# A change to a kernel

A Trainium2 kernel in Tile. Each change is traced through the code before it is run; then its result is given, and at the end why.

## The inputs

From the reference program:

~~~python
kernel_name = 'mk_conv_preact_d2_conv_nhwc256_c4c22f'
~~~

The reference program's inputs, by name, type and shape:

~~~text
x: float32 [1, 128, 256, 256]
L0_conv_z: float32 [1, 256, 256, 128]
L0_conv_msa_mask: float32 [1, 128, 256]
L0_conv_ln_m_w: float32 [256]
L0_conv_ln_m_b: float32 [256]
L0_conv_ln_z_w: float32 [128]
L0_conv_ln_z_b: float32 [128]
L0_conv_Wq: float32 [256, 256]
L0_conv_Wk: float32 [256, 256]
L0_conv_Wv: float32 [256, 256]
L0_conv_Wb: float32 [8, 128]
L0_conv_Wg: float32 [256, 256]
L0_conv_bg: float32 [256]
L0_conv_Wo: float32 [256, 256]
L0_conv_bo: float32 [256]
L1_conv_w_in: float32 [768, 256]
L1_conv_b_in: float32 [768]
L1_conv_w_out: float32 [256, 256]
L1_conv_b_out: float32 [256]
~~~

## The kernel

This version passes the check below. Parts that the changes do not touch are left out, as marked.

~~~python
import math
from contextlib import ExitStack
import concourse.bass as bass
import concourse.tile as tile
from concourse import mybir
from concourse.masks import make_identity
from concourse._compat import with_exitstack
F32 = mybir.dt.float32
AF = mybir.ActivationFunctionType
ALU = mybir.AluOpType
AX = mybir.AxisListType
PSUM = bass.MemoryType.PSUM
DRAM = bass.MemoryType.DRAM
P = 128
NEG = -1e30
BIG = 3.0e38
def bcast(ap, axis, n):
    ap = ap.unsqueeze(axis)
    shape = list(ap.shape)
    shape[axis] = n
    return ap.broadcast_to(shape)
@with_exitstack
# ... lines 23 to 46 left out
):
    nc = tc.nc
    S, I, C = x.shape
    CZ = z.shape[2]
    H = wbT.shape[1]
    D0 = C // H
    H1, D1, BAND = 4, 64, 16
    G = 32
    GE = C // G
    NB = I // P
    KC = C // P
    NP = S // 2
    N2 = 2 * I
    assert (I, C, CZ, H, D0, NB, KC) == (256, 256, 128, 8, 32, 2, 2)
    QS = 1.0 / math.sqrt(D0)
    QS1 = 1.0 / math.sqrt(D1)
    const = ctx.enter_context(tc.tile_pool(name="const", bufs=1))
    dram = ctx.enter_context(tc.tile_pool(name="dram", bufs=1, space=DRAM))
    ident = const.tile([P, P], F32, name="ident")
    make_identity(nc, ident)
    ones = const.tile([P, P], F32, name="ones")
    nc.vector.memset(ones, 1.0)
    avg = const.tile([P, P], F32, name="avg")
    nc.vector.memset(avg, 1.0 / P)
    mhalf = const.tile([P, 64], F32, name="mhalf")
    nc.vector.memset(mhalf, -0.5)
    def load_chunks(src, n, name):
        t = const.tile([P, src.shape[0] // P, n], F32, name=name)
        nc.sync.dma_start(t, src.rearrange("(k p) n -> p k n", p=P))
        return t
    def load_col(src, name):
        t = const.tile([P, src.shape[0] // P], F32, name=name)
        nc.sync.dma_start(t, src.rearrange("(k p) -> p k", p=P))
        return t
    def load_row(src, name):
        n = src.shape[0]
        t = const.tile([P, n], F32, name=name)
        nc.sync.dma_start(t, src.unsqueeze(0).broadcast_to([P, n]))
        return t
    def gn_stats(src_tile, n, st, j):
        for g in range(G):
            nc.vector.bn_stats(st[:, g, j, :], src_tile[:, :, g * GE : (g + 1) * GE])
    def gn_merge(src_tile, n, run, j, pool):
# ... lines 90 to 92 left out
        st = pool.tile([P, G, 1, 6], F32, name="gst", tag="gst", bufs=2)
        d = pool.tile([P, G, 2], F32, name="gd", tag="gd", bufs=2)
        d2 = pool.tile([P, G, 2], F32, name="gd2", tag="gd2", bufs=2)
# ... lines 96 to 107 left out
    def gn_finish(st, nj, pool, psum, tag):
        mv = pool.tile([P, G, 2], F32, name=f"mv_{tag}", tag="gn_mv")
        for g in range(G):
            nc.vector.bn_aggr(mv[:, g, :], st[:, g, :, :].rearrange("p a b -> p (a b)"))
        mean_p = pool.tile([P, G], F32, name=f"mean_{tag}", tag="gn_a")
        nc.vector.tensor_copy(mean_p, mv[:, :, 0])
        ps = psum.tile([P, 512], F32, name=f"gps_{tag}", tag="mm")
        nc.tensor.matmul(ps[:, :G], avg, mean_p, start=True, stop=True)
        mu = pool.tile([P, G], F32, name=f"mu_{tag}", tag="gn_b")
        nc.vector.tensor_copy(mu, ps[:, :G])
        d = pool.tile([P, G], F32, name=f"d_{tag}", tag="gn_c")
# ... lines 119 to 121 left out
        ps2 = psum.tile([P, 512], F32, name=f"gps2_{tag}", tag="mm")
        nc.tensor.matmul(ps2[:, :G], avg, d, start=True, stop=True)
        rs = pool.tile([P, G], F32, name=f"rs_{tag}", tag="gn_d")
        nc.vector.tensor_scalar_add(rs, ps2[:, :G], 1e-5)
        nc.gpsimd.tensor_tensor(rs, rs, mhalf[:, :G], ALU.pow)
        M = const.tile([P, C], F32, name=f"M_{tag}")
        R = const.tile([P, C], F32, name=f"R_{tag}")
# ... lines 129 to 131 left out
    def gn_apply(dst, src, M, R):
        n = src.shape[1]
        nc.gpsimd.tensor_tensor(dst, src, bcast(M, 1, n), ALU.subtract)
        nc.gpsimd.tensor_tensor(dst, dst, bcast(R, 1, n), ALU.mult)
    def rows(ap, s0, n):
        return ap[s0 : s0 + n].rearrange("s (b p) c -> p (s b) c", p=P)
    GA = min(16, S)
    bias_sb = const.tile([P, NB, H, I], F32, name="bias_sb")
# ... lines 140 to 146 left out
    wb = const.tile([CZ, H], F32, name="wb")
# ... lines 148 to 157 left out
    mT = const.tile([P, NB, S], F32, name="mT")
    nc.sync.dma_start(mT, maskT.rearrange("(b p) s -> p b s", p=P))
    qb = const.tile([P, KC], F32, name="qb")
    kb = const.tile([P, KC], F32, name="kb")
    vb_r = const.tile([P, C], F32, name="vb_r")
    bz_r = const.tile([P, H], F32, name="bz_r")
    with tc.tile_pool(name="pre", bufs=2) as pre, tc.tile_pool(
        name="pre1", bufs=1
    ) as pre1, tc.tile_pool(name="pre_ps", bufs=2, space=PSUM) as pps:
        lnb_w = pre1.tile([P, KC, P], F32, name="lnb_w")
        for k in range(KC):
            nc.vector.tensor_scalar_mul(lnb_w[:, k, :], ones, lnb_c[:, k : k + 1])
        for w, dst in ((wq, qb), (wk, kb)):
            for m in range(KC):
                ps = pps.tile([P, 512], F32, name="b_ps", tag="mm")
# ... lines 173 to 179 left out
        ps = pps.tile([P, 512], F32, name="b_ps", tag="mm")
# ... lines 181 to 183 left out
        lzb_w = pre1.tile([P, P], F32, name="lzb_w")
        nc.vector.tensor_scalar_mul(lzb_w, ones, lzb_c)
        ps = pps.tile([P, 512], F32, name="b_ps", tag="mm")
# ... lines 187 to 198 left out
        st0 = pre1.tile([P, G, nga, 6], F32, name="st0")
        JB = 32
        zjobs = [(b, j) for b in range(NB) for j in range(0, I, JB)]
        def z_front(b, j0):
            zt = pre.tile([P, JB, CZ], F32, name="zt", tag="zt", bufs=3)
            nc.sync.dma_start(zt, z[b * P : (b + 1) * P, j0 : j0 + JB, :])
            st = pre.tile([P, JB, 6], F32, name="zst", tag="zst")
            for j in range(JB):
                nc.vector.bn_stats(st[:, j, :], zt[:, j, :])
            mu = pre.tile([P, JB], F32, name="zmu", tag="zmu")
            df = pre.tile([P, JB], F32, name="zdf", tag="zdf")
            var = pre.tile([P, JB], F32, name="zvar", tag="zvar")
# ... lines 211 to 218 left out
            rs = pre.tile([P, JB], F32, name="zrs", tag="zrs")
            nt = pre.tile([P, JB], F32, name="znt", tag="znt")
            nc.scalar.activation(rs, var, AF.Sqrt)
            nc.vector.reciprocal(rs, rs)
            nc.vector.tensor_mul(nt, rs, rs)
            nc.vector.tensor_mul(nt, nt, var)
# ... lines 225 to 227 left out
        def z_back(b, j0, zt, rs):
            ps_b = pps.tile([P, JB, H], F32, name="ps_b", tag="bias")
            def project(q, zT):
                for a in range(4):
                    nc.tensor.matmul(ps_b[:, q * 4 + a, :], zT[:, a, :], wb, start=True, stop=True)
            last = None
            for q in range(JB // 4):
                ps_t = pps.tile([P, 512], F32, name="ps_t", tag="zT", bufs=3)
                for a in range(4):
                    nc.tensor.transpose(ps_t[:, a * P : (a + 1) * P], zt[:, q * 4 + a, :], ident)
                zT = pre.tile([P, 4, P], F32, name="zT", tag="zT", bufs=3)
# ... lines 239 to 243 left out
            bt = pre.tile([P, JB, H], F32, name="bt", tag="bt")
# ... lines 245 to 250 left out
        for j in range(nga):
            xa = pre.tile([P, GA * NB, C], F32, name="xa", tag="xa")
# ... lines 253 to 261 left out
    GB = min(8, S)
    ngb = S // GB
    HS = 2
    x1 = [dram.tile([GB, I, C], F32, name=f"x1_{j}") for j in range(ngb)]
    st1 = const.tile([P, G, 1, 6], F32, name="st1")
    with tc.tile_pool(name="l0", bufs=2) as sb, tc.tile_pool(
        name="l0s", bufs=4
    ) as sm, tc.tile_pool(name="ps_mm", bufs=2, space=PSUM) as ps_mm, tc.tile_pool(
        name="ps_s", bufs=3, space=PSUM
    ) as ps_s, tc.tile_pool(name="ps_t", bufs=2, space=PSUM) as ps_t, tc.tile_pool(
        name="ps_o", bufs=1, space=PSUM
    ) as ps_o:
        def mm(name):
            return ps_mm.tile([P, 512], F32, name=name, tag="mm")
        def prep(p, d):
            s0 = 2 * p
            xt = sb.tile([P, 2 * NB, C], F32, name="xt", tag="xt")
            nc.sync.dma_start(xt, rows(x, s0, 2))
            mj = sb.tile([P, 2, I], F32, name="mj", tag="mj", bufs=1)
            nc.sync.dma_start(mj, mask[s0 : s0 + 2, :].unsqueeze(0).broadcast_to([P, 2, I]))
            xg = sb.tile([P, 2 * NB, C], F32, name="xg", tag="xg")
# ... lines 283 to 286 left out
            st = sm.tile([P, 2 * NB, 6], F32, name="lst", tag="lst")
            mv = sm.tile([P, 2 * NB, 2], F32, name="lmv", tag="lmv")
# ... lines 289 to 292 left out
            rs = sm.tile([P, 2 * NB], F32, name="lrs", tag="lrs")
# ... lines 294 to 296 left out
            xn = sb.tile([P, 2 * NB, C], F32, name="xn", tag="xn", bufs=1)
# ... lines 298 to 302 left out
            xgT = sb.tile([P, KC, N2], F32, name="xgT", tag="xgT", bufs=1)
            xnT = sb.tile([P, KC, N2], F32, name="xnT", tag="xnT")
# ... lines 305 to 311 left out
            qT = sb.tile([P, KC, N2], F32, name="qT", tag="qT")
            kT = sb.tile([P, KC, N2], F32, name="kT", tag="kT")
            gT = sb.tile([P, KC, N2], F32, name="gT", tag="gT")
# ... lines 315 to 328 left out
            v = sb.tile([P, 2, NB, C], F32, name="v", tag="v")
# ... lines 330 to 342 left out
            am = sb.tile([P, 2, NB, I], F32, name="am", tag="am")
# ... lines 344 to 351 left out
        def masked_bias(d, r, c):
            n = H // KC
            bm = sb.tile([P, NB, n, I], F32, name="bm", tag="bm")
            for b in range(NB):
                nc.gpsimd.tensor_tensor(
                    bm[:, b], bias_sb[:, b, c * n : (c + 1) * n, :], bcast(d["am"][:, r, b, :], 1, n), ALU.add
                )
            return bm
        def scores(d, r, hs, row):
            ps, es = {}, {}
            for h in hs:
                ps[h] = ps_s.tile([P, NB, I], F32, name="ps_sc", tag="s")
            for b in range(NB):
                for h in hs:
                    c, q = divmod(h, P // D0)
                    rs = slice(q * D0, (q + 1) * D0)
                    nc.tensor.matmul(
                        ps[h][:, b, :],
                        d["qT"][rs, c, r * I + b * P : r * I + (b + 1) * P],
                        d["kT"][rs, c, r * I : (r + 1) * I],
                        start=True, stop=True,
                    )
            for h in hs:
                q = h % (P // D0)
                t = sm.tile([P, NB, I], F32, name="t", tag="t", bufs=3)
                for b in range(NB):
                    nc.vector.tensor_tensor_reduce(
                        t[:, b, :], ps[h][:, b, :], row["bm"][:, b, q, :], -1.0, BIG, ALU.add, ALU.min,
                        row["nmx"][:, b, h : h + 1],
                    )
                es[h] = sm.tile([P, NB, I], F32, name="e", tag="e", bufs=3)
                for b in range(NB):
                    nc.scalar.activation(
                        es[h][:, b, :], t[:, b, :], AF.Exp, bias=row["nmx"][:, b, h : h + 1], scale=-1.0,
                        accum_out=row["sum"][:, b, h : h + 1],
                    )
            return es
        def values(h, e):
            ps = ps_t.tile([P, NB, I], F32, name="ps_pt", tag="t")
            for jc in range(NB):
                for b in range(NB):
                    nc.tensor.transpose(
                        ps[:, jc, b * P : (b + 1) * P], e[:, b, jc * P : (jc + 1) * P], ident
                    )
            eT = sm.tile([P, NB, I], F32, name="eT", tag="eT", bufs=4)
            if h % 2 == 0:
                nc.scalar.copy(eT, ps)
            else:
                nc.vector.tensor_copy(eT, ps)
            return eT
        def apply_values(d, r, h, row, eT):
            c, q = divmod(h, P // D0)
            for jc in range(NB):
                nc.tensor.matmul(
                    row["o"][q * D0 : (q + 1) * D0, c, :],
                    d["v"][:, r, jc, h * D0 : (h + 1) * D0],
                    eT[:, jc, :],
                    start=(jc == 0), stop=(jc == NB - 1),
                )
        def finish_row(d, r, row, xo):
            rc = sm.tile([P, NB, H], F32, name="rc", tag="rc")
            nc.vector.reciprocal(rc, row["sum"])
            re = sb.tile([P, NB, H, D0], F32, name="re", tag="re", bufs=1)
            for b in range(NB):
                nc.gpsimd.tensor_copy(re[:, b], bcast(rc[:, b, :], 2, D0))
            ps = mm("ps_r")
            rv = ps.rearrange("p (c i) -> p c i", c=KC)
            ref = re.rearrange("p b h d -> p b (h d)")
            for c in range(KC):
                for b in range(NB):
                    nc.tensor.transpose(
                        rv[:, c, b * P : (b + 1) * P], ref[:, b, c * P : (c + 1) * P], ident
                    )
            gr = sb.tile([P, KC, I], F32, name="gr", tag="gr", bufs=1)
            nc.vector.scalar_tensor_tensor(
                gr, d["gT"][:, :, r * I : (r + 1) * I], 1.0, rv, ALU.add, ALU.mult
            )
            oT = sb.tile([P, KC, I], F32, name="oT", tag="oT")
# ... lines 430 to 444 left out
        for p in range(NP):
# ... lines 446 to 450 left out
            def drain1():
                r_, h_, e_ = pend1.pop(0)
                pend2.append((r_, h_, values(h_, e_)))
            def drain2():
                r_, h_, eT_ = pend2.pop(0)
                if h_ == 0:
                    rws[r_]["o"] = ps_o.tile([P, KC, I], F32, name="ps_ov", tag="o")
                apply_values(d, r_, h_, rws[r_], eT_)
                if h_ == H - 1:
                    s = 2 * p + r_
                    finish_row(d, r_, rws[r_], xo[:, (s % GB) * NB : (s % GB + 1) * NB, :])
            if (2 * p) % GB == 0:
                xo = sb.tile([P, GB * NB, C], F32, name="xo", tag="xo")
            for r, h in work:
                if h == 0:
                    rws.append(
                        dict(
                            nmx=sm.tile([P, NB, H], F32, name="nmx", tag="nmx"),
                            sum=sm.tile([P, NB, H], F32, name="sum", tag="sum"),
# ... lines 470 to 493 left out
    W = P - BAND
    WM = I - 2 * W
    KM0, KM = W - BAND, WM + 2 * BAND
    bw = const.tile([W, 2, P], F32, name="bw")
    bmid = const.tile([WM, KM], F32, name="bmid")
    nc.gpsimd.memset(bw, 0.0)
    nc.gpsimd.memset(bmid, 0.0)
    def band(t, off, n):
        for sign in (1, -1):
            nc.gpsimd.affine_select(
                out=t, in_=t, compare_op=ALU.is_ge, fill=NEG,
                base=BAND + sign * off, pattern=[[sign, n]], channel_multiplier=-sign,
            )
# ... lines 507 to 509 left out
    with tc.tile_pool(name="l1", bufs=2) as sb, tc.tile_pool(
        name="l1s", bufs=4
    ) as sm, tc.tile_pool(name="ps1_mm", bufs=2, space=PSUM) as ps_mm, tc.tile_pool(
        name="ps1_s", bufs=3, space=PSUM
    ) as ps_s, tc.tile_pool(name="ps1_t", bufs=2, space=PSUM) as ps_t, tc.tile_pool(
        name="ps1_o", bufs=1, space=PSUM
    ) as ps_o:
        def mm1(name):
            return ps_mm.tile([P, 512], F32, name=name, tag="mm")
        def prep1(p, d):
            s0 = 2 * p
            xt = sb.tile([P, 2 * NB, C], F32, name="xt1", tag="xt", bufs=3)
            nc.sync.dma_start(xt, rows(x1[s0 // GB], s0 % GB, 2))
            xg = sb.tile([P, 2 * NB, C], F32, name="xg1", tag="xg")
# ... lines 524 to 527 left out
            xgT = sb.tile([P, KC, N2], F32, name="xgT1", tag="xgT")
# ... lines 529 to 534 left out
            qT = sb.tile([P, KC, N2], F32, name="qT1", tag="qT")
            kT = sb.tile([P, KC, N2], F32, name="kT1", tag="kT")
# ... lines 537 to 548 left out
            v = sb.tile([P, 2, NB, C], F32, name="v1", tag="v")
            vm = sb.tile([KM, 2, C], F32, name="vm1", tag="vm")
# ... lines 551 to 575 left out
        def scores1(d, r, c):
            e = sm.tile([W, 2, 2, P], F32, name="e1", tag="e", bufs=3)
            em = sm.tile([WM, 2, KM], F32, name="em1", tag="em", bufs=3)
            nmx = sm.tile([W, 2, 2], F32, name="nmx1", tag="nmx")
            nmm = sm.tile([WM, 2], F32, name="nmm1", tag="nmm")
            sm_w = sm.tile([W, 2, 2], F32, name="sum1", tag="sum")
            sm_m = sm.tile([WM, 2], F32, name="summ1", tag="summ")
            wins = ((0, W, 0, P, 0), (I - W, W, I - P, P, P), (W, WM, KM0, KM, 2 * P))
            pss = [ps_s.tile([P, 512], F32, name="ps_sc1", tag="s") for _ in range(2)]
# ... lines 585 to 593 left out
            for q, ps in enumerate(pss):
                t = sm.tile([W, 2, P], F32, name="t1", tag="t", bufs=3)
                tm = sm.tile([WM, KM], F32, name="tm1", tag="tm", bufs=3)
# ... lines 597 to 612 left out
            rw = sm.tile([W, 2, 2], F32, name="rw1", tag="rw")
            rm = sm.tile([WM, 2], F32, name="rm1", tag="rm")
            nc.vector.reciprocal(rw, sm_w)
            nc.vector.reciprocal(rm, sm_m)
            nc.gpsimd.tensor_tensor(
                e.rearrange("p q w j -> p (q w) j"), e.rearrange("p q w j -> p (q w) j"),
# ... lines 619 to 622 left out
        def values1(e, em):
            ps = ps_t.tile([P, 512], F32, name="ps_pt1", tag="t")
# ... lines 625 to 630 left out
            eT = sm.tile([P, 2, 2, W], F32, name="eT1", tag="eT", bufs=4)
            emT = sm.tile([KM, 2, WM], F32, name="emT1", tag="emT", bufs=4)
# ... lines 633 to 635 left out
        def apply1(d, r, c, o, eT, emT):
            for q in range(2):
                hs = slice((2 * c + q) * D1, (2 * c + q + 1) * D1)
                oq = o[q * D1 : (q + 1) * D1, c, :]
                for w in range(2):
                    q0 = 0 if w == 0 else I - W
                    nc.tensor.matmul(oq[:, q0 : q0 + W], d["v"][:, r, w, hs], eT[:, q, w, :], start=True, stop=True)
                nc.tensor.matmul(oq[:, W : W + WM], d["vm"][:, r, hs], emT[:, q, :], start=True, stop=True)
        def finish1(d, r, o, yo):
            oT = sb.tile([P, KC, I], F32, name="oT1", tag="oT")
# ... lines 646 to 660 left out
        for p in range(NP):
            nxt = {}
            ahead = prep1(p + 1, nxt) if p + 1 < NP else iter(())
            yo = sb.tile([P, 2 * NB, C], F32, name="yo", tag="yo")
            pend1, pend2, os = [], [], {}
            def step1():
                r_, c_, e_ = pend1.pop(0)
                pend2.append((r_, c_, values1(*e_)))
            def step2():
                r_, c_, eT_ = pend2.pop(0)
                if c_ == 0:
                    os[r_] = ps_o.tile([P, KC, I], F32, name="ps_o1", tag="o")
                apply1(d, r_, c_, os[r_], *eT_)
                if c_ == KC - 1:
                    finish1(d, r_, os[r_], yo)
# ... lines 676 to 718 left out
):
    nc = tc.nc
    S, I, C = x.shape
    CZ = z.shape[2]
    H = wbT.shape[1]
    D0 = C // H
    H1, D1, BAND = 4, 64, 16
    G = 32
    GE = C // G
    NB = I // P
    KC = C // P
    NP = S // 2
    N2 = 2 * I
    assert (I, C, CZ, H, D0, NB, KC) == (256, 256, 128, 8, 32, 2, 2)
    QS = 1.0 / math.sqrt(D0)
    QS1 = 1.0 / math.sqrt(D1)
    const = ctx.enter_context(tc.tile_pool(name="const", bufs=1))
    dram = ctx.enter_context(tc.tile_pool(name="dram", bufs=1, space=DRAM))
    ident = const.tile([P, P], F32, name="ident")
    make_identity(nc, ident)
    ones = const.tile([P, P], F32, name="ones")
    nc.vector.memset(ones, 1.0)
    avg = const.tile([P, P], F32, name="avg")
    nc.vector.memset(avg, 1.0 / P)
    mhalf = const.tile([P, 64], F32, name="mhalf")
    nc.vector.memset(mhalf, -0.5)
    def load_chunks(src, n, name):
        t = const.tile([P, src.shape[0] // P, n], F32, name=name)
        nc.sync.dma_start(t, src.rearrange("(k p) n -> p k n", p=P))
        return t
    def load_col(src, name):
        t = const.tile([P, src.shape[0] // P], F32, name=name)
        nc.sync.dma_start(t, src.rearrange("(k p) -> p k", p=P))
        return t
    def load_row(src, name):
        n = src.shape[0]
        t = const.tile([P, n], F32, name=name)
        nc.sync.dma_start(t, src.unsqueeze(0).broadcast_to([P, n]))
        return t
    def gn_stats(src_tile, n, st, j):
        for g in range(G):
            nc.vector.bn_stats(st[:, g, j, :], src_tile[:, :, g * GE : (g + 1) * GE])
    def gn_merge(src_tile, n, run, j, pool):
# ... lines 762 to 764 left out
        st = pool.tile([P, G, 1, 6], F32, name="gst", tag="gst", bufs=2)
        d = pool.tile([P, G, 2], F32, name="gd", tag="gd", bufs=2)
        d2 = pool.tile([P, G, 2], F32, name="gd2", tag="gd2", bufs=2)
# ... lines 768 to 779 left out
    def gn_finish(st, nj, pool, psum, tag):
        mv = pool.tile([P, G, 2], F32, name=f"mv_{tag}", tag="gn_mv")
        for g in range(G):
            nc.vector.bn_aggr(mv[:, g, :], st[:, g, :, :].rearrange("p a b -> p (a b)"))
        mean_p = pool.tile([P, G], F32, name=f"mean_{tag}", tag="gn_a")
        nc.vector.tensor_copy(mean_p, mv[:, :, 0])
        ps = psum.tile([P, 512], F32, name=f"gps_{tag}", tag="mm")
        nc.tensor.matmul(ps[:, :G], avg, mean_p, start=True, stop=True)
        mu = pool.tile([P, G], F32, name=f"mu_{tag}", tag="gn_b")
        nc.vector.tensor_copy(mu, ps[:, :G])
        d = pool.tile([P, G], F32, name=f"d_{tag}", tag="gn_c")
# ... lines 791 to 793 left out
        ps2 = psum.tile([P, 512], F32, name=f"gps2_{tag}", tag="mm")
        nc.tensor.matmul(ps2[:, :G], avg, d, start=True, stop=True)
        rs = pool.tile([P, G], F32, name=f"rs_{tag}", tag="gn_d")
        nc.vector.tensor_scalar_add(rs, ps2[:, :G], 1e-5)
        nc.gpsimd.tensor_tensor(rs, rs, mhalf[:, :G], ALU.pow)
        M = const.tile([P, C], F32, name=f"M_{tag}")
        R = const.tile([P, C], F32, name=f"R_{tag}")
# ... lines 801 to 803 left out
    def gn_apply(dst, src, M, R):
        n = src.shape[1]
        nc.gpsimd.tensor_tensor(dst, src, bcast(M, 1, n), ALU.subtract)
        nc.gpsimd.tensor_tensor(dst, dst, bcast(R, 1, n), ALU.mult)
    def rows(ap, s0, n):
        return ap[s0 : s0 + n].rearrange("s (b p) c -> p (s b) c", p=P)
    GA = min(16, S)
    eb = const.tile([P, H, NB, I], F32, name="eb")
# ... lines 812 to 817 left out
    w_out = const.tile([P, KC, C], F32, name="w_out")
# ... lines 819 to 822 left out
    wb = const.tile([CZ, H], F32, name="wb")
# ... lines 824 to 833 left out
    qb = const.tile([P, KC], F32, name="qb")
    kb = const.tile([P, KC], F32, name="kb")
    vb_r = const.tile([P, C], F32, name="vb_r")
    bz_r = const.tile([P, H], F32, name="bz_r")
    ok = const.tile([P, 4], F32, name="ok")
    nc.vector.memset(ok, 1.0)
    def check(src, lo, hi, col, pool):
        n, m = src.shape
        a = pool.tile([n, m], F32, name="chk", tag="chk", bufs=1)
        nc.vector.tensor_scalar(a, src, lo, None, ALU.is_gt)
        nc.vector.scalar_tensor_tensor(a, src, hi, a, ALU.is_lt, ALU.mult)
        nc.vector.tensor_reduce(ok[:n, col : col + 1], a, AX.X, ALU.min)
    def group_pairs(src, g):
        return src[:, :, g * GE : (g + 2) * GE].rearrange("p n (h e) -> p n e h", h=2)
    def finish_moments(run, n, pool, psum, tag):
        ps = psum.tile([P, 512], F32, name=f"gps_{tag}", tag="mm")
        mean_p = pool.tile([P, G], F32, name=f"mean_{tag}", tag="gn_a")
        nc.vector.tensor_copy(mean_p, run[:, :, 1])
        nc.tensor.matmul(ps[:, :G], avg, mean_p, start=True, stop=True)
        mu = pool.tile([P, G], F32, name=f"mu_{tag}", tag="gn_b")
        nc.vector.tensor_copy(mu, ps[:, :G])
        d = pool.tile([P, G], F32, name=f"d_{tag}", tag="gn_c")
# ... lines 856 to 858 left out
        ps2 = psum.tile([P, 512], F32, name=f"gps2_{tag}", tag="mm")
        nc.tensor.matmul(ps2[:, :G], avg, d, start=True, stop=True)
        rs = pool.tile([P, G], F32, name=f"rs_{tag}", tag="gn_d")
        nc.vector.tensor_scalar_add(rs, ps2[:, :G], 1e-5)
        nc.gpsimd.tensor_tensor(rs, rs, mhalf[:, :G], ALU.pow)
        M = const.tile([P, C], F32, name=f"M_{tag}")
        R = const.tile([P, C], F32, name=f"R_{tag}")
# ... lines 866 to 868 left out
    with tc.tile_pool(name="pre", bufs=2) as pre, tc.tile_pool(
        name="pre1", bufs=1
    ) as pre1, tc.tile_pool(name="pre_ps", bufs=2, space=PSUM) as pps:
        lnb_w = pre1.tile([P, KC, P], F32, name="lnb_w")
        for k in range(KC):
            nc.vector.tensor_scalar_mul(lnb_w[:, k, :], ones, lnb_c[:, k : k + 1])
        for w, dst in ((wq, qb), (wk, kb)):
            for m in range(KC):
                ps = pps.tile([P, 512], F32, name="b_ps", tag="mm")
# ... lines 878 to 884 left out
        ps = pps.tile([P, 512], F32, name="b_ps", tag="mm")
# ... lines 886 to 888 left out
        lzb_w = pre1.tile([P, P], F32, name="lzb_w")
        nc.vector.tensor_scalar_mul(lzb_w, ones, lzb_c)
        ps = pps.tile([P, 512], F32, name="b_ps", tag="mm")
# ... lines 892 to 902 left out
        ps = pps.tile([P, 512], F32, name="b_ps", tag="mm")
# ... lines 904 to 906 left out
        st0 = pre1.tile([P, nga, G, 3], F32, name="st0")
        IB, IS = 32, 64
        zjobs = [(b, i) for b in range(NB) for i in range(0, I, IB)]
        wbz = pre1.tile([P, 4, 4, H], F32, name="wbz")
# ... lines 911 to 913 left out
        def z_front(b, i0):
            nonlocal zrs
            zt = pre.tile([P, IB, CZ], F32, name="zt", tag="zt", bufs=3)
            nc.sync.dma_start(zt, z[i0 : i0 + IB, b * P : (b + 1) * P, :].rearrange("i p c -> p i c"))
            st = pre.tile([P, IB, 3], F32, name="zst", tag="zst")
# ... lines 919 to 924 left out
            if at == 0:
                zrs = pre.tile([P, IS], F32, name="zrs", tag="zrs", bufs=3)
# ... lines 927 to 930 left out
        def z_back(b, i0, zt, rs):
            nonlocal ps_b
            at = i0 % IS
            if at == 0:
                ps_b = pps.tile([P, 512], F32, name="ps_b", tag="bias", bufs=1)
            for j in range(at // 16, (at + IB) // 16):
                zTs = []
                for g in range(4):
                    ps_t = pps.tile([P, 512], F32, name="ps_t", tag="zT", bufs=3)
# ... lines 940 to 942 left out
                    zT = pre.tile([P, 512], F32, name="zT", tag="zT", bufs=10)
# ... lines 944 to 952 left out
            bT = pre.tile([P, 512], F32, name="bT", tag="bT")
            nc.scalar.copy(bT, ps_b)
            ps_k = pps.tile([P, 4, 4, 4, H], F32, name="ps_k", tag="keys", bufs=1)
# ... lines 956 to 959 left out
            bt = pre.tile([P, IS, H], F32, name="bt", tag="bt")
# ... lines 961 to 971 left out
        def x_block(j):
            xa = pre.tile([P, GA * NB, C], F32, name="xa", tag="xa")
            nc.sync.dma_start(xa, rows(x, j * GA, GA))
            for g in range(0, G, 2):
                nc.vector.bn_stats(st0[:, j, g : g + 2, :].rearrange("p g f -> p (g f)"), group_pairs(xa, g))
        def x_moments():
            each = GA * NB * GE
            run = pre1.tile([P, G, 3], F32, name="run0")
            d = pre1.tile([P, nga, G], F32, name="run0_d")
            nc.vector.tensor_reduce(run[:, :, 1], st0[:, :, :, 1].rearrange("p j g -> p g j"), AX.X, ALU.add)
            nc.vector.tensor_scalar_mul(run[:, :, 1], run[:, :, 1], 1.0 / nga)
            nc.vector.tensor_tensor(d, st0[:, :, :, 1], bcast(run[:, :, 1], 1, nga), ALU.subtract)
            nc.vector.scalar_tensor_tensor(d, d, float(each), d, ALU.mult, ALU.mult)
            nc.vector.tensor_tensor(d, d, st0[:, :, :, 2], ALU.add)
            nc.vector.tensor_reduce(run[:, :, 2], d.rearrange("p j g -> p g j"), AX.X, ALU.add)
            return finish_moments(run, nga * each, pre1, pps, "l0")
        behind, nx = None, 0
        for n, job in enumerate(zjobs):
            front = z_front(*job)
            if behind is not None:
                z_back(*behind)
            behind = (*job, *front)
            if nx < nga and nx * 12 <= n * nga:
                x_block(nx)
                nx += 1
                if nx == nga:
                    M0, R0 = x_moments()
        assert nx == nga
        z_back(*behind)
    GB = min(8, S)
    HQ = P // D0
    NT = 2 * NB
    x1 = [dram.tile([GB, I, C], F32, name=f"x1_{j}") for j in range(S // GB)]
    rsum = dram.tile([NP, HQ, 2, KC, I], F32, name="rsum")
    st1 = const.tile([P, G, 3], F32, name="st1")
    with tc.tile_pool(name="l0", bufs=2) as sb, tc.tile_pool(
        name="l0s", bufs=4
    ) as sm, tc.tile_pool(name="ps_mm", bufs=2, space=PSUM) as ps_mm, tc.tile_pool(
        name="ps_s", bufs=2, space=PSUM
    ) as ps_s, tc.tile_pool(name="ps_o", bufs=2, space=PSUM) as ps_o:
        def mm(name):
            return ps_mm.tile([P, 512], F32, name=name, tag="mm")
        class Pair:
            def __init__(self, p):
                self.p = p
                self.xt = sb.tile([P, NT, C], F32, name="xt", tag="xt", bufs=5)
                nc.sync.dma_start(self.xt, rows(x, 2 * p, 2))
            def centre(self):
                self.xg = sb.tile([P, NT, C], F32, name="xg", tag="xg", bufs=3)
                nc.gpsimd.tensor_tensor(self.xg, self.xt, bcast(M0, 1, NT), ALU.subtract)
            def scale(self):
                nc.gpsimd.tensor_tensor(self.xg, self.xg, bcast(R0, 1, NT), ALU.mult)
            def residual(self):
                nc.gpsimd.tensor_tensor(self.xt, self.xt, bcast(bo_r, 1, NT), ALU.add)
            def moments(self):
                st = sm.tile([P, NT, 6], F32, name="lst", tag="lst")
                self.mv = sm.tile([P, NT, 2], F32, name="lmv", tag="lmv")
                for t in range(NT):
                    nc.vector.bn_stats(st[:, t, :], self.xg[:, t, :])
                for t in range(NT):
                    nc.vector.bn_aggr(self.mv[:, t, :], st[:, t, :])
                self.rs = sm.tile([P, NT], F32, name="lrs", tag="lrs")
                nc.vector.tensor_scalar_add(self.rs, self.mv[:, :, 1], 1e-5)
            def root(self):
                nc.gpsimd.tensor_tensor(self.rs, self.rs, mhalf[:, :NT], ALU.pow)
            def norm(self, r):
                if r == 0:
                    self.xn = sb.tile([P, NT, C], F32, name="xn", tag="xn")
                for t in range(r * NB, (r + 1) * NB):
                    nc.vector.tensor_scalar(
                        self.xn[:, t, :], self.xg[:, t, :], self.mv[:, t, 0:1], self.rs[:, t : t + 1],
                        ALU.subtract, ALU.mult,
                    )
            def turn(self, src, name):
                dst = sb.tile([P, KC, N2], F32, name=name, tag=name)
                for k in range(KC):
                    ps = mm("ps_x")
                    for t in range(NT):
                        nc.tensor.transpose(ps[:, t * P : (t + 1) * P], src[:, t, k * P : (k + 1) * P], ident)
                    nc.scalar.copy(dst[:, k, :], ps)
                return dst
            def turn_g(self):
                self.xgT = self.turn(self.xg, "xgT")
            def turn_n(self):
                self.xnT = self.turn(self.xn, "xnT")
            def project(self, which, m):
                w, src, b, fn, sc = {
                    "gT": (wg, "xgT", bg_c, AF.Tanh, 0.5),
                    "qT": (wq, "xnT", qb, AF.Identity, 1.0),
                    "kT": (wk, "xnT", kb, AF.Identity, 1.0),
                }[which]
                if m == 0:
                    setattr(self, which, sb.tile([P, KC, N2], F32, name=which, tag=which, bufs=3 if which == "gT" else 2))
                ps = mm("ps_p")
                for k in range(KC):
                    nc.tensor.matmul(
                        ps, w[:, k, m * P : (m + 1) * P], getattr(self, src)[:, k, :],
                        start=(k == 0), stop=(k == KC - 1),
                    )
                nc.scalar.activation(
                    getattr(self, which)[:, m, :], ps, fn, bias=b[:, m : m + 1], scale=sc
                )
            def values(self, r):
                if r == 0:
                    self.v = sb.tile([P, 2, NB, C], F32, name="v", tag="v")
                self.ps_v = mm("ps_v")
                for b in range(NB):
                    t = r * NB + b
                    for k in range(KC):
                        nc.tensor.matmul(
                            self.ps_v[:, b * C : (b + 1) * C], self.xnT[:, k, t * P : (t + 1) * P], wv[:, k, :],
                            start=(k == 0), stop=(k == KC - 1),
                        )
            def keep_values(self, r):
                nc.vector.tensor_tensor(
                    self.v[:, r, :, :], self.ps_v.rearrange("p (b c) -> p b c", b=NB),
                    bcast(vb_r, 1, NB), ALU.add,
                )
            def scores(self, r, c):
                self.pss = [ps_s.tile([P, 2, NB, I], F32, name="ps_sc", tag="s") for _ in range(2)]
                for b in range(NB):
                    for q in range(HQ):
                        rs = slice(q * D0, (q + 1) * D0)
                        nc.tensor.matmul(
                            self.pss[q // 2][:, q % 2, b, :],
                            self.kT[rs, c, r * I + b * P : r * I + (b + 1) * P],
                            self.qT[rs, c, r * I : (r + 1) * I],
                            start=True, stop=True,
                        )
                self.es = []
                for a in range(2):
                    e = sm.tile([P, 2, NB, I], F32, name="e", tag=f"e{a}", bufs=2)
                    nc.scalar.activation(e, self.pss[a], AF.Exp)
                    self.es.append(e)
                return self.es
            def add_bias(self, r, c, es):
                for a in range(2):
                    h = c * HQ + 2 * a
                    eng = nc.vector if a == 0 else nc.gpsimd
                    eng.tensor_tensor(es[a], es[a], eb[:, h : h + 2], ALU.mult)
            def apply(self, r, c, es):
                o = ps_o.tile([P, 2, I], F32, name="ps_ov", tag="o")
                for what in range(2):
                    for b in range(NB):
                        for q in range(HQ):
                            h = c * HQ + q
                            w = self.v[:, r, b, h * D0 : (h + 1) * D0] if what == 0 else ones[:, :D0]
                            nc.tensor.matmul(
                                o[q * D0 : (q + 1) * D0, what, :], w, es[q // 2][:, q % 2, b, :],
                                start=(b == 0), stop=(b == NB - 1),
                            )
                self.o = o
            def gate(self, r, c):
                if (r, c) == (0, 0):
                    self.rv = sb.tile([P, 2, KC, I], F32, name="rv", tag="rv")
                if c == 0:
                    self.oT = sb.tile([P, KC, I], F32, name="oT", tag="oT")
                o = self.o
                nc.vector.reciprocal(self.rv[:, r, c, :], o[:, 1, :])
                gr = sm.tile([P, I], F32, name="gr", tag="gr", bufs=2)
                nc.vector.scalar_tensor_tensor(
                    gr, self.gT[:, c, r * I : (r + 1) * I], 1.0, self.rv[:, r, c, :], ALU.add, ALU.mult
                )
                nc.vector.tensor_tensor(self.oT[:, c, :], o[:, 0, :], gr, ALU.mult)
                if (r, c) == (1, KC - 1):
                    nc.sync.dma_start(
                        rsum[self.p].rearrange("q r c i -> q (r c i)"),
                        self.rv[0:P:D0].rearrange("q r c i -> q (r c i)"),
                    )
            def out_row(self, r):
                nonlocal xo
                s = 2 * self.p + r
                if s % GB == 0:
                    xo = sb.tile([P, GB * NB, C], F32, name="xo", tag="xo")
                self.ps_y = mm("ps_y")
                for b in range(NB):
                    for k in range(KC):
                        nc.tensor.matmul(
                            self.ps_y[:, b * C : (b + 1) * C], self.oT[:, k, b * P : (b + 1) * P], wo[:, k, :],
                            start=(k == 0), stop=(k == KC - 1),
                        )
            def keep_row(self, r):
                s = 2 * self.p + r
                nc.vector.tensor_tensor(
                    xo[:, (s % GB) * NB : (s % GB + 1) * NB, :], self.ps_y.rearrange("p (b c) -> p b c", b=NB),
                    self.xt[:, r * NB : (r + 1) * NB, :], ALU.add,
                )
                if (s + 1) % GB == 0:
                    j = s // GB
                    nc.sync.dma_start(x1[j].rearrange("s (b p) c -> p (s b) c", p=P), xo)
                    moments_of(xo, j)
        xo = None
        later = []
        def moments_of(src, j):
            new = st1 if j == 0 else sm.tile([P, G, 3], F32, name="gst", tag="gst", bufs=2)
            for g in range(0, G, 2):
                later.append(lambda g=g: nc.vector.bn_stats(
                    new[:, g : g + 2, :].rearrange("p g f -> p (g f)"), group_pairs(src, g)))
            if j == 0:
                return
            d = sm.tile([P, G], F32, name="gd", tag="gd", bufs=2)
            d2 = sm.tile([P, G], F32, name="gd2", tag="gd2", bufs=2)
            each = float(GB * NB * GE)
            def merge():
                nc.vector.tensor_sub(d, new[:, :, 1], st1[:, :, 1])
                nc.vector.scalar_tensor_tensor(d2, d, each * j / (j + 1), d, ALU.mult, ALU.mult)
                nc.vector.tensor_add(d2, d2, new[:, :, 2])
                nc.vector.tensor_add(st1[:, :, 2], st1[:, :, 2], d2)
                nc.vector.scalar_tensor_tensor(
                    st1[:, :, 1], d, 1.0 / (j + 1), st1[:, :, 1], ALU.mult, ALU.add
                )
            later.append(merge)
        def some(n):
            for _ in range(min(n, len(later))):
                later.pop(0)()
        def nothing(*_):
            pass
        class Nobody:
            def __getattr__(self, name):
                return nothing
        def pair(p):
            return Pair(p) if p < NP else Nobody()
        now, nxt, nn = pair(0), pair(1), pair(2)
        for d in (now, nxt):
            d.centre()
            d.scale()
            d.residual()
            d.moments()
            d.root()
            for r in range(2):
                d.norm(r)
        now.turn_g()
        now.turn_n()
        for which in ("gT", "qT", "kT"):
            for m in range(KC):
                now.project(which, m)
        for r in range(2):
            now.values(r)
            now.keep_values(r)
        with tc.manual_schedule():
            was, es = Nobody(), None
            for p in range(NP):
                nn3 = pair(p + 3)
                e = now.scores(0, 0)
                nn.centre()
                now.add_bias(0, 0, e)
                was.apply(1, 1, es)
                was.gate(1, 1)
                nxt.turn_g()
                nxt.project("gT", 0)
                nxt.project("gT", 1)
                some(2)
                es = e
                e = now.scores(0, 1)
                nn.scale()
                now.add_bias(0, 1, e)
                now.apply(0, 0, es)
                was.out_row(1)
                was.keep_row(1)
                now.gate(0, 0)
                nxt.turn_n()
                nxt.project("qT", 0)
                some(1)
                es = e
                e = now.scores(1, 0)
                now.add_bias(1, 0, e)
                nn.moments()
                nn.root()
                now.apply(0, 1, es)
                now.gate(0, 1)
                nxt.values(0)
                nxt.keep_values(0)
                nxt.project("kT", 0)
                nxt.values(1)
                nxt.keep_values(1)
                es = e
                e = now.scores(1, 1)
                nn.residual()
                now.add_bias(1, 1, e)
                now.apply(1, 0, es)
                now.out_row(0)
                now.gate(1, 0)
                now.keep_row(0)
                nn.norm(0)
                nn.norm(1)
                nxt.project("kT", 1)
                nxt.project("qT", 1)
                some(2)
                es = e
                was, now, nxt, nn = now, nxt, nn, nn3
            was.apply(1, 1, es)
            was.gate(1, 1)
            was.out_row(1)
            was.keep_row(1)
            some(len(later))
        M1, R1 = finish_moments(st1, S * NB * GE, sb, ps_mm, "l1")
    W = P + BAND
    bw = const.tile([P, NB, W], F32, name="bw")
    nc.gpsimd.memset(bw, 1.0)
    for b in range(NB):
        off = b * (I - W) - b * P
        for sign in (1, -1):
            nc.gpsimd.affine_select(
                out=bw[:, b, :], in_=bw[:, b, :], compare_op=ALU.is_ge, fill=0.0,
                base=BAND + sign * off, pattern=[[sign, W]], channel_multiplier=-sign,
            )
    DH = P // H1
    rsum1 = dram.tile([NP, H1, 2, I], F32, name="rsum1")
    with tc.tile_pool(name="l1", bufs=2) as sb, tc.tile_pool(
        name="l1s", bufs=4
    ) as sm, tc.tile_pool(name="ps1_mm", bufs=2, space=PSUM) as ps_mm, tc.tile_pool(
        name="ps1_s", bufs=2, space=PSUM
    ) as ps_s, tc.tile_pool(name="ps1_o", bufs=1, space=PSUM) as ps_o:
        def mm1(name):
            return ps_mm.tile([P, 512], F32, name=name, tag="mm")
        nM1 = const.tile([P, KC], F32, name="nM1")
        R1c = const.tile([P, KC], F32, name="R1c")
        for k in range(KC):
            ps = mm1("ps_mr")
            for n, src in enumerate((M1, R1)):
                nc.tensor.transpose(ps[:, n * P : (n + 1) * P], src[:, k * P : (k + 1) * P], ident)
            nc.vector.tensor_scalar_mul(nM1[:, k : k + 1], ps[:, 0:1], -1.0)
            nc.vector.tensor_copy(R1c[:, k : k + 1], ps[:, P : P + 1])
            nc.vector.tensor_scalar_mul(w_in[:, k, :], w_in[:, k, :], R1c[:, k : k + 1])
        def prep1(p, d):
            s0 = 2 * p
            xt = sb.tile([P, 2 * NB, C], F32, name="xt1", tag="xt", bufs=3)
            nc.sync.dma_start(xt, rows(x1[s0 // GB], s0 % GB, 2))
            xb = sb.tile([P, 2 * NB, C], F32, name="xb1", tag="xb", bufs=3)
            nc.gpsimd.tensor_tensor(xb, xt, bcast(bout_r, 1, 2 * NB), ALU.add)
            d["xb"] = xb
            xgT = sb.tile([P, KC, N2], F32, name="xgT1", tag="xgT")
            for k in range(KC):
                ps = mm1("ps_x1")
                for t in range(2 * NB):
                    nc.tensor.transpose(ps[:, t * P : (t + 1) * P], xt[:, t, k * P : (k + 1) * P], ident)
                nc.scalar.activation(xgT[:, k, :], ps, AF.Identity, bias=nM1[:, k : k + 1])
            yield
            qT = sb.tile([P, KC, N2], F32, name="qT1", tag="qT")
            kT = sb.tile([P, KC, N2], F32, name="kT1", tag="kT")
            for n, dst in ((0, qT), (1, kT)):
                for m in range(KC):
                    ps = mm1("ps_p1")
                    for k in range(KC):
                        nc.tensor.matmul(
                            ps, w_in[:, k, n * C + m * P : n * C + (m + 1) * P], xgT[:, k, :],
                            start=(k == 0), stop=(k == KC - 1),
                        )
                    nc.scalar.activation(
                        dst[:, m, :], ps, AF.Identity, bias=bin_c[:, n * KC + m : n * KC + m + 1]
                    )
                    yield
            v = sb.tile([P, 2, NB, C], F32, name="v1", tag="v")
            for r in range(2):
                ps = mm1("ps_v1")
                for b in range(NB):
                    t = r * NB + b
                    for k in range(KC):
                        nc.tensor.matmul(
                            ps[:, b * C : (b + 1) * C], xgT[:, k, t * P : (t + 1) * P], w_in[:, k, 2 * C : 3 * C],
                            start=(k == 0), stop=(k == KC - 1),
                        )
                nc.vector.tensor_tensor(
                    v[:, r, :, :], ps.rearrange("p (b c) -> p b c", b=NB), bcast(bv1_r, 1, NB), ALU.add
                )
                yield
            d.update(qT=qT, kT=kT, v=v)
        def q0(b):
            return b * (I - W)
        def scores1(d, r):
            es = []
            for c in range(KC):
                ps = ps_s.tile([P, 2, 512], F32, name="ps_sc1", tag="s")
                for b in range(NB):
                    for q in range(2):
                        rs = slice(q * D1, (q + 1) * D1)
                        nc.tensor.matmul(
                            ps[:, q, b * W : (b + 1) * W],
                            d["kT"][rs, c, r * I + b * P : r * I + (b + 1) * P],
                            d["qT"][rs, c, r * I + q0(b) : r * I + q0(b) + W],
                            start=True, stop=True,
                        )
                e = sm.tile([P, 2, NB * W], F32, name="e1", tag=f"e{c}", bufs=3)
                nc.scalar.activation(e, ps[:, :, : NB * W], AF.Exp)
                nc.gpsimd.tensor_tensor(e, e, bcast(bw.rearrange("p b w -> p (b w)"), 1, 2), ALU.mult)
                es.append(e)
            return es
        def apply1(d, r, es):
            o = ps_o.tile([P, 2, I], F32, name="ps_o1", tag="o")
            su = ps_o.tile([P, I], F32, name="ps_su1", tag="su")
            for a in range(3):
                for b in range(NB):
                    for h in range(H1):
                        at = slice(h * DH, (h + 1) * DH)
                        to = o[at, a, q0(b) : q0(b) + W] if a < 2 else su[at, q0(b) : q0(b) + W]
                        w = d["v"][:, r, b, h * D1 + a * DH : h * D1 + (a + 1) * DH] if a < 2 else ones[:, :DH]
                        nc.tensor.matmul(
                            to, w, es[h // 2][:, h % 2, b * W : (b + 1) * W],
                            start=(b == 0), stop=(b == NB - 1), skip_group_check=True,
                        )
            rv = d["rv"]
            nc.vector.reciprocal(rv[:, r, :], su)
            oT = sb.tile([P, 2, I], F32, name="oT1", tag="oT", bufs=3)
            nc.vector.tensor_tensor(oT, o, bcast(rv[:, r, :], 1, 2), ALU.mult)
            return oT
        def finish1(d, r, oT, yo):
            ps = mm1("ps_y1")
            for b in range(NB):
                for k in range(KC):
                    nc.tensor.matmul(
                        ps[:, b * C : (b + 1) * C], oT[:, k, b * P : (b + 1) * P], w_out[:, k, :],
                        start=(k == 0), stop=(k == KC - 1),
                    )
            nc.vector.tensor_tensor(
                yo[:, r * NB : (r + 1) * NB, :], ps.rearrange("p (b c) -> p b c", b=NB),
                d["xb"][:, r * NB : (r + 1) * NB, :], ALU.add,
            )
        todo1, ends1 = [], []
        def back1():
            d_, r_, es_ = todo1.pop(0)
            ends1.append((d_, r_, apply1(d_, r_, es_)))
        def end_row1():
            d_, r_, oT_ = ends1.pop(0)
            if r_ == 0:
                d_["yo"] = sb.tile([P, 2 * NB, C], F32, name="yo", tag="yo")
            finish1(d_, r_, oT_, d_["yo"])
            if r_ == 1:
                p_ = d_["p"]
                nc.sync.dma_start(rows(out, 2 * p_, 2), d_["yo"])
                nc.sync.dma_start(
                    rsum1[p_].rearrange("q r i -> q (r i)"), d_["rv"][0:P:DH].rearrange("q r i -> q (r i)")
                )
        d = {}
        for _ in prep1(0, d):
            pass
        for p in range(NP):
            nxt = {}
            ahead = prep1(p + 1, nxt) if p + 1 < NP else iter(())
            d.update(p=p, rv=sb.tile([P, 2, I], F32, name="rv1", tag="rv", bufs=3))
# ... lines 1411 to 1428 left out
    with tc.tile_pool(name="chk", bufs=1) as ck, tc.tile_pool(name="chk_ps", bufs=1, space=PSUM) as cps:
        check(eb.rearrange("p h b i -> p (h b i)"), math.exp(-20.0), math.exp(20.0), 0, ck)
        for j, src in enumerate((rsum.rearrange("n q r c i -> (n q r c i)"), rsum1.rearrange("n q r i -> (n q r i)"))):
            t = ck.tile([P, src.shape[0] // P], F32, name=f"rs_all{j}")
            nc.sync.dma_start(t, src.rearrange("(a b) -> a b", a=P))
            check(t, 1e-16, 1e8, 1 + j, ck)
        t = ck.tile([S, I], F32, name="mask_all")
        nc.sync.dma_start(t, mask)
        check(t, 1e-15, 1e15, 3, ck)
        tot = ck.tile([P, 1], F32, name="okmin")
        nc.vector.tensor_reduce(tot, ok, AX.X, ALU.min)
        ps = cps.tile([P, 512], F32, name="ok_ps")
# ... lines 1441 to 1443 left out
def mixer_kernel(ctx, tc, *args):
    nc = tc.nc
    keep = ctx.enter_context(tc.tile_pool(name="verdict", bufs=1))
    verdict = keep.tile([1, 1], mybir.dt.int32, name="verdict")
    fast_kernel(tc, *args, verdict)
    again = nc.values_load(verdict[0:1, 0:1], min_val=0, max_val=1)
    with tc.If(again > 0):
        general_kernel(tc, *args)
def kernel(**inputs):
# ... lines 1453 to 1457 left out
    def laid(name, *how):
        a = _np.asarray(inputs[name])
        if how:
            a = how[0](a)
        return _np.ascontiguousarray(a)
# ... lines 1463 to 1489 left out
    for name, a in given:
        arrays[f"in_{name}_dram"] = a
        args.append(
            nc.dram_tensor(f"in_{name}_dram", a.shape, _mybir.dt.from_np(a.dtype), kind="ExternalInput").ap()
        )
    args.append(nc.dram_tensor("out_0_dram", x_shape[1:], _mybir.dt.float32, kind="ExternalOutput").ap())
# ... lines 1496 to 1500 left out
~~~

## The check

Each version is built for the chip and then run in the instruction-level simulator with its race detector on. The run must end, and the outputs must be finite and agree with the reference within bounds. A version can fail by a data race, a semaphore race, a deadlock, NaN or inf, wrong values, a read of memory that it has not written, or a refusal by the build. The simulator fills memory that was never written with NaN and refuses most reads of bytes that still belong to an earlier tile. Tile gives a tile its slot at its first write; tiles of one tag take their slots in the order in which the code first writes them, while other ready work may be reordered; a deadlock over slots is found when the kernel is built.

## Change 1, to the kernel above

~~~diff
--- before.py
+++ after.py
@@ -1121,13 +1121,14 @@
                                 start=(b == 0), stop=(b == NB - 1),
                             )
                 self.o = o
-            def gate(self, r, c):
+            def invert(self, r, c):
                 if (r, c) == (0, 0):
                     self.rv = sb.tile([P, 2, KC, I], F32, name="rv", tag="rv")
                 if c == 0:
                     self.oT = sb.tile([P, KC, I], F32, name="oT", tag="oT")
+                nc.vector.reciprocal(self.rv[:, r, c, :], self.o[:, 1, :])
+            def gate(self, r, c):
                 o = self.o
-                nc.vector.reciprocal(self.rv[:, r, c, :], o[:, 1, :])
                 gr = sm.tile([P, I], F32, name="gr", tag="gr", bufs=2)
                 nc.vector.scalar_tensor_tensor(
                     gr, self.gT[:, c, r * I : (r + 1) * I], 1.0, self.rv[:, r, c, :], ALU.add, ALU.mult
@@ -1216,6 +1217,7 @@
                 nn.centre()
                 now.add_bias(0, 0, e)
                 was.apply(1, 1, es)
+                was.invert(1, 1)
                 was.gate(1, 1)
                 nxt.turn_g()
                 nxt.project("gT", 0)
@@ -1226,6 +1228,7 @@
                 nn.scale()
                 now.add_bias(0, 1, e)
                 now.apply(0, 0, es)
+                now.invert(0, 0)
                 was.out_row(1)
                 was.keep_row(1)
                 now.gate(0, 0)
@@ -1235,23 +1238,25 @@
                 es = e
                 e = now.scores(1, 0)
                 now.add_bias(1, 0, e)
-                nn.moments()
-                nn.root()
+                nn.residual()
                 now.apply(0, 1, es)
+                now.invert(0, 1)
                 now.gate(0, 1)
                 nxt.values(0)
                 nxt.keep_values(0)
+                nn.moments()
+                nn.root()
                 nxt.project("kT", 0)
                 nxt.values(1)
                 nxt.keep_values(1)
                 es = e
                 e = now.scores(1, 1)
-                nn.residual()
                 now.add_bias(1, 1, e)
                 now.apply(1, 0, es)
+                now.invert(1, 0)
                 now.out_row(0)
+                now.keep_row(0)
                 now.gate(1, 0)
-                now.keep_row(0)
                 nn.norm(0)
                 nn.norm(1)
                 nxt.project("kT", 1)
@@ -1260,6 +1265,7 @@
                 es = e
                 was, now, nxt, nn = now, nxt, nn, nn3
             was.apply(1, 1, es)
+            was.invert(1, 1)
             was.gate(1, 1)
             was.out_row(1)
             was.keep_row(1)
~~~

### Trace

1. The hunks in order.
   - `gate` is split. New `invert(r, c)` binds `self.rv` (tag "rv") at (0,0), binds `self.oT` (tag "oT", pool default 2 buffers) at c == 0, and issues the reciprocal from PSUM `self.o[:, 1, :]` to `rv`. `gate` keeps `gr`, the multiply into `oT` and the `rsum` DMA.
   - `was.invert(1, 1)` is added directly before `was.gate(1, 1)`.
   - `now.invert(0, 0)` is added before `was.out_row(1)`, `was.keep_row(1)` and `now.gate(0, 0)`.
   - `nn.residual()` moves up to the (1,0) phase (`xt`), and `now.invert(0, 1)` is added before `gate(0, 1)`.
   - `nn.moments()` and `nn.root()` move after `nxt.keep_values(0)` (`lst`, `lmv`, `lrs`).
   - `now.invert(1, 0)` is added before `now.out_row(0)`; `keep_row(0)` now precedes `gate(1, 0)`.
   - `was.invert(1, 1)` is added in the tail.

2. Reciprocal operands. `nc.vector.reciprocal(self.rv[:, r, c, :], self.o[:, 1, :])` has one PSUM input and an SBUF output, in fp32. The Trainium skill's PSUM page lets VectorE read PSUM and limits it to one PSUM tensor input, so the instruction is legal. `o[:, 1, :]` is written by the `what == 1` matmuls with `ones`, issued in the `apply` just before. These are the operands it had before, and Tile derives the dependency between the engines.

3. Could `invert(0, 0)` disturb `was.out_row(1)`? At p=1, `now` is pair 1 and `was` is pair 0. `invert(0, 0)` rebinds attributes of pair 1 only, while `was.out_row(1)` reads pair 0's `oT`, whose two halves pair 0's `gate(1, 0)` and `gate(1, 1)` wrote. At p=0, `was` is `Nobody`, whose `__getattr__` returns `nothing` for `invert` as well. Separate objects settle this place.

4. `rv` at the same place: pair 1's first write into it comes after pair 0's `gate(1, 1)` issued its DMA from `rv`. With 2 buffers, pair 2 reuses pair 0's slot well after that DMA was issued. `gate(0, 0)` then reads `self.rv[:, 0, 0, :]`, which `invert(0, 0)` wrote under that name.

5. Does `residual` earlier change the value `centre` reads? `centre` reads `xt` at the top of the iteration, and the residual add in place follows it on the same engine, with the dependency tracked. `keep_row` reads `xt` only once this pair has become `now`, a later iteration. `moments` reads `xg` after `nn.scale()`, and `norm` reads `mv` and `rs` after `root`. Every producer still comes before its reader.

6. Phase (1,0) at p=0, with pair 0 as `now`. Follow the binding of `now.oT`:
   - `invert(0, 0)`: c == 0, so `oT` = tile A.
   - `gate(0, 0)` writes A[:, 0, :].
   - `invert(0, 1)`: c is 1, no rebinding; `gate(0, 1)` writes A[:, 1, :]. A now holds row 0.
   - `now.apply(1, 0, es)` sets `o`.
   - `invert(1, 0)`: c == 0, so `self.oT = sb.tile(...)` makes `oT` = tile B, and the reciprocal writes `rv[:, 1, 0, :]`. Nothing writes B.
   - `now.out_row(0)` issues matmuls with `self.oT[:, k, b * P : (b + 1) * P]` as stationary operand, for b in 0..1 and k in 0..1.

7. Which tile does `out_row(0)` read? The attribute is looked up when the method runs, so it is B. The only write of `oT` is `nc.vector.tensor_tensor(self.oT[:, c, :], o[:, 0, :], gr, ALU.mult)` in `gate`. B[:, 0, :] is first written by `gate(1, 0)`, placed after `out_row(0)` and `keep_row(0)`; B[:, 1, :] is first written by `gate(1, 1)` in the next iteration or the tail. All four matmuls therefore read bytes with no earlier writer. Before the diff, the binding sat in `gate(1, 0)`, after `out_row(0)`, so A was read.

8. This recurs in every iteration, p=0 included. Tile A is complete but never projected. B has no slot at the time of the read, since a tile gets its slot at its first write. No semaphore can repair it: a dependency tracker has no earlier write to wait for, and the later write becomes a write after read.

9. Remaining places. `keep_row(0)` before `gate(1, 0)` reads `ps_y` and `xt` only, with no new hazard of its own. In the tail, `was.invert(1, 1)` has c == 1, so `was.oT` stays B, which `gate(1, 1)` completes before `out_row(1)`.

10. Weighing: the one fault is certain on every schedule and appears in the first iteration. The earliest symptom to expect is a read of an unwritten `oT` tile, refused as such; NaN in `x1` or a refusal at build over a tile without a slot are less likely ways for the same fault to surface. Forecast: failure by reading memory that was never written.

Verdict before the run: it reads memory that it has not written, or goes out of bounds (chance of passing: 2 in 100).

### Result

The version read memory that it had not written, or went out of bounds.

~~~text
RuntimeError: Attempt to read data for sbuf tensor oT_2198 (id: 281) accessed memory that's potentially conflicting with
  - xa_1347 (line 973, id: 173)
~~~

## Trying a fix

Steps 6 to 8 found this: the refused `oT_2198` is tile B, bound by `invert(1, 0)` before `out_row(0)`; the bytes still count as `xa_1347`'s, from line 973. Binding must follow `out_row(0)`, so it returns to `gate`; `invert` keeps the reciprocal.

~~~diff
--- before.py
+++ after.py
@@ -1125,8 +1125,8 @@
                 if (r, c) == (0, 0):
                     self.rv = sb.tile([P, 2, KC, I], F32, name="rv", tag="rv")
+                nc.vector.reciprocal(self.rv[:, r, c, :], self.o[:, 1, :])
+            def gate(self, r, c):
                 if c == 0:
                     self.oT = sb.tile([P, KC, I], F32, name="oT", tag="oT")
-                nc.vector.reciprocal(self.rv[:, r, c, :], self.o[:, 1, :])
-            def gate(self, r, c):
                 o = self.o
                 gr = sm.tile([P, I], F32, name="gr", tag="gr", bufs=2)
~~~

`out_row(0)` now reads the tile that `gate(0, 0)` and `gate(0, 1)` filled, and `gate(1, 0)` binds the next one afterwards. The two `oT` slots suffice: `was.out_row(1)` still precedes `gate(0, 0)`. No tile is added. The remaining risk is a fault in the moved `residual`, `moments` or `keep_row` that the refusal hid; their producers and readers keep their order, so a pass is likely. Chance of passing: 95 in 100.

The patched version passed the check.

The run confirms that row 0's tile is projected again and that no second fault showed; the patched version was not run on a chip. The patch cures the fault and gives up only the early `oT` binding; the early reciprocals and moved calls stay, none tested alone. "Binding must follow `out_row(0)`" is too strong: `out_row` could also read a saved reference. Calling `now.invert(1, 0)` after `now.out_row(0)` is another place to mend.

## Why change 1 failed

The stated check decides the case: it refuses most reads of bytes that still belong to an earlier tile, this matmul read of `oT` among them, and a tile gets its slot only at its first write. Before the change the binding in `gate(1, 0)` came after `out_row(0)`. By the code a chip would be harmed too: row 0 of each pair would be projected from stale SBUF bytes, with no earlier write for a wait to attach to (not run).

The trace in hindsight. The forecast was right. Steps 6 and 7 decided it, by following the binding of `self.oT` to the four matmuls of `out_row(0)`, and they hold. The result settles step 10's doubt: the symptom is a refused read, not NaN and not a refusal at build. Step 8's "B has no slot at the time of the read" rests on the stated first-write rule; the message does not tell how the address was chosen. The deciding steps used no left-out lines. The reordered `residual`, `moments` and `keep_row` calls remain in the patched version, which passed.

To carry over. When a change moves the binding of a new tile to an attribute earlier, as the split of `gate` did, check every reader of that attribute between the new and the old place of the binding. Such a reader picks up the new tile instead of the one it read before, and before the new tile's first write it reads unwritten bytes.
